# A change to a kernel

A Trainium2 kernel in raw Bass. Each change is traced through the code before it is run; then its result is given, and at the end why.

## The inputs

From the reference program:

~~~python
kernel_name = 'mk_adj_ffn_d1_adj_r2_cd6fce'
_drawn_inputs = setup_inputs
def setup_inputs(seed: int=0):
    np.random.seed(seed)
    _w = jnp.asarray
    def _rec_inputs():
        import jax
        import jax.numpy as jnp
        _gk = jax.random.key(seed)
        x = -0.0005207 + 1.001 * jax.random.normal(jax.random.fold_in(_gk, 1), (1354, 128), jnp.float32)
        _a = jax.random.bernoulli(jax.random.fold_in(_gk, 2), 0.0118168, (1354, 1354))
        adj = _a.astype(jnp.int32)
        return (x, adj)
    x, adj = _rec_inputs()
    def _L0_gnn_setup():
        import jax, jax.numpy as jnp
        import numpy as np
        NEG_INF = -9000000000000000.0
        key = jax.random.key(seed)
        k1, k2, k3 = jax.random.split(key, 3)
        N, D = (4096, 128)
        h = jax.random.normal(k1, (N, D), dtype=jnp.float32)
        adj = jax.random.randint(k2, (N, N), 0, 2, dtype=jnp.int32)
        a = jax.random.normal(k3, (2 * D, 1), dtype=jnp.float32) * 0.1
        return {'h': h, 'adj': adj, 'a': a}
    _L0_gnn_all = _L0_gnn_setup()
    _L0_gnn_in = {k: v for k, v in _L0_gnn_all.items() if k in ('a',)}
    del _L0_gnn_all
    def _L0_ffn_setup():
        import jax, jax.numpy as jnp
        import numpy as np
        D_IN, D_HID, D_OUT = (128, 256, 128)
        N_EXPERTS, TOP_K = (64, 2)
        B, S = (8, 2048)
        key = jax.random.key(seed)
        ks = jax.random.split(key, 8)
        scale_in = 1.0 / np.sqrt(D_IN)
        scale_hid = 1.0 / np.sqrt(D_HID)
        return {'x': jax.random.normal(ks[0], (B, S, D_IN), dtype=jnp.float32), 'Wr': jax.random.uniform(ks[1], (D_IN, N_EXPERTS), jnp.float32, -scale_in, scale_in), 'br': jax.random.uniform(ks[2], (N_EXPERTS,), jnp.float32, -scale_in, scale_in), 'W1': jax.random.uniform(ks[3], (N_EXPERTS, D_IN, D_HID), jnp.float32, -scale_in, scale_in), 'b1': jax.random.uniform(ks[4], (N_EXPERTS, D_HID), jnp.float32, -scale_in, scale_in), 'W2': jax.random.uniform(ks[5], (N_EXPERTS, D_HID, D_OUT), jnp.float32, -scale_hid, scale_hid), 'b2': jax.random.uniform(ks[6], (N_EXPERTS, D_OUT), jnp.float32, -scale_hid, scale_hid)}
    _L0_ffn_all = _L0_ffn_setup()
    _L0_ffn_in = {k: v for k, v in _L0_ffn_all.items() if k in ('Wr', 'br', 'W1', 'b1', 'W2', 'b2')}
    del _L0_ffn_all
    return {'x': x, 'adj': adj, 'L0_gnn_a': _L0_gnn_in['a'], 'L0_ffn_Wr': _L0_ffn_in['Wr'], 'L0_ffn_br': _L0_ffn_in['br'], 'L0_ffn_W1': _L0_ffn_in['W1'], 'L0_ffn_b1': _L0_ffn_in['b1'], 'L0_ffn_W2': _L0_ffn_in['W2'], 'L0_ffn_b2': _L0_ffn_in['b2']}
def setup_inputs(seed=0):
    import zlib
    import numpy as np
    out = dict(_drawn_inputs(seed))
    spreads = {}
    factors = {'L0_ffn_b1': 4.105}
    for name, (base, spread) in spreads.items():
        noise = np.random.default_rng([zlib.crc32(name.encode()), seed]).standard_normal(out[name].shape)
        drawn = base * np.exp(spread * noise) if base else spread * noise
        out[name] = jnp.asarray(drawn.astype(out[name].dtype))
    for name, factor in factors.items():
        out[name] = (out[name] * factor).astype(out[name].dtype)
    return out
~~~

## The kernel

This version passes the check below. Parts that the changes do not touch are left out, as marked.

~~~python
from contextlib import ExitStack
import concourse.bass as bass
from concourse import mybir
F32 = mybir.dt.float32
BF16 = mybir.dt.bfloat16
I32 = mybir.dt.int32
U32 = mybir.dt.uint32
ALU = mybir.AluOpType
ACT = mybir.ActivationFunctionType
AX_X = mybir.AxisListType.X
P = 128
BANK = 512
# ... lines 13 to 19 stand in the diff
WINDOWS = 4
FLUSH_AT = (9, 12, 15, 18, 21)
FLUSHES = len(FLUSH_AT)
class Steps:
    def __init__(self, eng, sem):
        self.eng, self.sem, self.n = eng, sem, 0
    def clear(self):
        self.eng.sem_clear(self.sem)
        self.n = 0
    def tick(self, ins):
        self.n += 1
        ins.then_inc(self.sem, 1)
        return self.n
    def after(self, n):
        self.eng.wait_ge(self.sem, n)
    def link(self, ins):
        self.after(self.tick(ins))
def gat_moe(nc, x, adj, a, Wr, br, W1, b1, W2, b2, out):
    N, D = x.shape
    E, _, H = W1.shape
    HC = H // P
    NT = -(-N // P)
    LAST = N - P * (NT - 1)
    NP = NT * P
    R = 2 * N
    RT = -(-R // P)
    RLAST = R - P * (RT - 1)
    WMAX = -(-N // CAP)
# ... lines 48 to 53 stand in the diff
        def sb(name, shape, dt=F32):
            return ctx.enter_context(nc.sbuf_tensor(name, shape, dt))
        def sem(name):
            return ctx.enter_context(nc.semaphore(name))
        banks = [ctx.enter_context(nc.psum_tensor(f"bank{i}", [P, BANK], F32)) for i in range(8)]
        pt_bank, o_bank, xh2T_bank, c_bank = banks[0:3], banks[4:6], banks[6], banks[7]
        rp_bank, off_bank = banks[6], banks[3]
        rank_banks = ((banks[2], 0, 8), (banks[1], 8, NT))
        gT_banks, bias_banks = (banks[0], banks[4], banks[0]), (banks[5], banks[6], banks[4])
        x_bank, h_bank, y_bank, back_bank = banks[0:2], banks[2:4], banks[4:6], banks[6:8]
        xh2_dram = nc.dram_tensor("xh2_rows", [N, D], F32, kind="Internal").ap()
        y_dram = nc.dram_tensor("expert_rows", [2 * NP, D], F32, kind="Internal").ap()
        x_sb = sb("x_sb", [P, NT, D])
        a2_sb = sb("a2_sb", [P, 1])
        a1_bc = sb("a1_bc", [P, D])
        w1_terms = sb("w1_terms", [P, 2, D])
        Wr_sb = sb("Wr_sb", [P, E])
        br_bc = sb("br_bc", [P, E])
        b1_sb = sb("b1_sb", [E, H])
        b2_sb = sb("b2_sb", [E, D])
        identf = sb("identf", [P, P])
        before = sb("before", [P, P], BF16)
        ones_bf = sb("ones_bf", [P, P], BF16)
        ones_f = sb("ones_f", [P, P])
        iota_e = sb("iota_e", [P, E])
        iota_p = sb("iota_p", [P, P])
# ... lines 80 to 87 left out
        rstd = sb("rstd", [P, NT])
        hx = sb("hx", [P, NT, D + 1])
        hT = sb("hT", [P, NP])
        a2_bc = sb("a2_bc", [P, P])
        aw2_bc = sb("aw2_bc", [P, NP])
        w1s = sb("w1s", [P, NT])
        adj_sb = sb("adj_sb", [P, 2, N], I32)
        mask = sb("mask", [P, 2, N], BF16)
        low = sb("low", [P, 2, N])
        relu_s = sb("relu_s", [P, 2, NP])
        soft = sb("soft", [P, 2, NP])
        zmin = sb("zmin", [P, 2])
        pT = sb("pT", [P, 2, NT, P])
        rden = sb("rden", [P, 2])
        x1 = sb("x1", [P, NT, D])
        bn2 = sb("bn2", [P, 2, 6])
        mv2 = sb("mv2", [P, 2, 2])
        ve2 = sb("ve2", [P, 2])
        rstd2 = sb("rstd2", [P, 2])
        xh2 = sb("xh2", [P, 2, D])
        xh2T = sb("xh2T", [P, 2, P])
        logit = sb("logit", [P, NT, E])
        top8 = sb("top8", [P, NT, 8])
        idx8 = sb("idx8", [P, NT, 8], U32)
        exp2 = sb("exp2", [P, 2, NT])
        oh = sb("oh", [P, 2, NT, E], BF16)
# ... lines 114 to 128 stand in the diff
        dst_parts = sb("dst_parts", [P, 2, RT])
        dst_f = sb("dst_f", [P, RT])
        second = sb("second", [P, RT])
        src_i = sb("src_i", [P, RT], I32)
        dst_i = sb("dst_i", [P, RT], I32)
        offs = sb("offs", [1, E + 1])
        off_i = sb("off_i", [1, E], I32)
        last_off_i = sb("last_off_i", [1, E + 2], I32)
        guard = sb("guard", [1, 2 * E])
        most = sb("most", [1, 1])
        general_i = sb("general_i", [1, 1], I32)
        window_at = sb("window_at", [1, E, WMAX])
        window_i = sb("window_i", [1, E * WMAX], I32)
        ge = sb("ge", [P, NT])
        gden = sb("gden", [P, NT])
        gate = sb("gate", [P, 2, NT])
        gate_rest = sb("gate_rest", [P, 2, NT])
        gate_parts = sb("gate_parts", [P, 3, 2, NT], BF16)
# ... lines 147 to 166 stand in the diff
        a2_in = sem("a2_in")
        adj_in = [sem(f"adj_in{i}") for i in range(2)]
        ident_ready = sem("ident_ready")
        filled = sem("filled")
        stats_ready = sem("stats_ready")
        rstd_ready = sem("rstd_ready")
        h_ready = sem("h_ready")
        hT_ps = sem("hT_ps")
        hT_ready = sem("hT_ready")
        w1_ready = sem("w1_ready")
        w2bc_ps = sem("w2bc_ps")
        w2bc_ready = sem("w2bc_ready")
        a2_ready = sem("a2_ready")
        b1T_ps = sem("b1T_ps")
        b1T_ready = sem("b1T_ready")
        mask_ready = sem("mask_ready")
        low_ready = sem("low_ready")
        first_low = sem("first_low")
        relu_ready = sem("relu_ready")
        z_ready = sem("z_ready")
        p_ready = sem("p_ready")
        pT_ps = sem("pT_ps")
        pT_act = sem("pT_act")
        pT_dve = sem("pT_dve")
        o_ps = sem("o_ps")
        xh2_ready = sem("xh2_ready")
# ... lines 193 to 202 left out
        rank_ps = sem("rank_ps")
        diff_ready = sem("diff_ready")
        gexp_ready = sem("gexp_ready")
        gates_ready = sem("gates_ready")
        gmat2_ready = sem("gmat2_ready")
        gate_parts_ready = sem("gate_parts_ready")
        tile_oh_ready = sem("tile_oh_ready")
        tok_oh_ready = sem("tok_oh_ready")
        col_ready = sem("col_ready")
        squares_ready = sem("squares_ready")
        act_col_oh_ready = sem("act_col_oh_ready")
        gate_oh_ready = sem("gate_oh_ready")
        gates_ps = sem("gates_ps")
        sorted_gate_ready = sem("sorted_gate_ready")
        picked_ready = sem("picked_ready")
        off_ps = sem("off_ps")
        off_ready = sem("off_ready")
        positions_ready = sem("positions_ready")
        guard_ready = sem("guard_ready")
        pos_oh_ready = sem("pos_oh_ready")
        dst_ps = sem("dst_ps")
        src_ready = sem("src_ready")
        dst_ready = sem("dst_ready")
        general_ready = sem("general_ready")
        windows_made = sem("windows_made")
# ... lines 228 to 234 stand in the diff
        h_ps = sem("h_ps")
        hid_ready = sem("hid_ready")
        y_ps = sem("y_ps")
        yT_ready = sem("yT_ready")
        staged = sem("staged")
        back_ps = sem("back_ps")
        rows_ready = sem("rows_ready")
        y_out = sem("y_out")
        g_w_in = [sem(f"g_w_in{i}") for i in range(2)]
        g_w_free = sem("g_w_free")
        g_window = sem("g_window")
        g_h_ps = sem("g_h_ps")
        g_hid = sem("g_hid")
        g_y_ps = sem("g_y_ps")
        g_yT = sem("g_yT")
        gT_ps = sem("gT_ps")
        gT_ready = sem("gT_ready")
        bias_ps = sem("bias_ps")
        bias_done = sem("bias_done")
        y2_in = [sem(f"y2_in{i}") for i in range(NCH + 1)]
        sums_done = [sem(f"sums_done{i}") for i in range(NCH + 1)]
        out_written = sem("out_written")
        dve_link = sem("dve_link")
        pool_link = sem("pool_link")
        const_made = sem("const_made")
        passed = sem("passed")
        ZEROS = 5
        LOADS = 4
        STEADY0, STEADY1 = 3, 7
# ... lines 264 to 274 stand in the diff
        def chunk_tiles(c):
            return list(range(c * TPC, min((c + 1) * TPC, NT)))
        def attention_steps(eng, step, steps=None):
            for t in range(-3, STEADY0):
                step(t, t % 2)
            with eng.Fori(STEADY0 // 2, STEADY1 // 2) as i:
                if steps:
                    steps.clear()
                step(i * 2 + 1, 1)
                step(i * 2 + 2, 0)
            if steps:
                steps.clear()
            for t in range(STEADY1, NT + 2):
                step(t, t % 2)
        def has(u):
            return not isinstance(u, int) or 0 <= u < NT
        def needs(eng, semaphore, value):
            if not isinstance(value, int) or value > 0:
                eng.wait_ge(semaphore, value)
        def wait_apart(eng, semaphore, value):
            eng.wait_ge(semaphore, value)
            if not isinstance(value, int):
                eng.sem_inc(passed, 1)
        def tiles3(buf, k, n):
            return buf[:, 0:k * P].rearrange("p (t c) -> p t c", c=P)[:, :, 0:n]
# ... lines 300 to 304 left out
        class Positions:
            def __init__(self, eng):
                self.eng, self.loads, self.values = eng, 0, []
            def load(self, table, n=UNROLL):
# ... lines 309 to 314 left out
        def tiles_for(e):
            return min(-(-CAP * (e + 1) // P), RT)
        def tiles_ahead(e):
            return min(tiles_for(e + 3), e + 3)
        def expert_steps(step):
            def run(eng):
                for e in range(2 * UNROLL):
                    step(e, e % UNROLL, e // UNROLL)
                with eng.Fori(2, ITERS) as it:
                    for k in range(UNROLL):
                        step(it * UNROLL + k, k, it)
                step(E, 0, ITERS)
                step(E + 1, 1, ITERS)
            return run
        assert tiles_for(2 * UNROLL - 1) == RT and FLUSHES * (ITERS - 1) < RT
        def flush_tile(e, k, it):
            back = k + UNROLL in FLUSH_AT
            if not back and k not in FLUSH_AT:
                return None
            j = FLUSH_AT.index(k + UNROLL * back)
            m = (it - back) * FLUSHES + j
            return None if isinstance(e, int) and (m < 0 or e >= E) else (m, j % 2)
        STAGED0 = FLUSHES * 2 - sum(s >= UNROLL for s in FLUSH_AT)
        assert SLOPE * (E - 1) - SLACK >= P * (FLUSHES * (ITERS - 1) + sum(s < UNROLL for s in FLUSH_AT) + 1)
        LEFT = [m for m in range(RT) if m // FLUSHES * UNROLL + FLUSH_AT[m % FLUSHES] >= E]
        rows_of_sorted = lambda m: RLAST if isinstance(m, int) and m == RT - 1 else P
        def by_choice(buf):
            return buf[:, :, :, :].rearrange("p k t m -> p (k t) m")
        block = ctx.enter_context(nc.Block())
        @block.sync
        def _(sp):
            for c in range(NCH):
                ts = [t for t in chunk_tiles(c) if rows_of(t) == P]
                sp.dma_start(x_sb[:, ts[0]:ts[-1] + 1, :],
                             x[P * ts[0]:P * (ts[-1] + 1), :].rearrange("(t p) d -> p t d", p=P)).then_inc(x_in[c], 16)
                if c == NCH - 1:
# ... lines 351 to 357 stand in the diff
                             W2[bass.ds(e0, 2), :, :].rearrange("e (c p) d -> p (e c) d", p=P)).then_inc(w_in[pair], 16)
            def step(t, par):
                q = (par + 1) % 2
                if has(t + 3) and not (isinstance(t, int) and t + 3 < 2):
                    n = rows_of(t + 3)
                    sp.wait_ge(mask_ready, t + 2)
# ... lines 364 to 370 stand in the diff
                    sp.dma_start(xh2_dram[bass.ds((t - 2) * P, n), :], xh2[0:n, par, :]).then_inc(xh2_out[par], 16)
# ... lines 372 to 378 stand in the diff
                        sp.wait_ge(g_w_free, i * 2 + u + 1)
                        sp.dma_start(w1_ring[:, u:u + 1, :],
                                     W1[bass.ds(i * 2 + u, 1), :, :].rearrange("e p h -> p e h")).then_inc(g_w_in[u], 16)
                        sp.dma_start(w2_ring[:, u:u + 1, :, :].rearrange("p e c d -> p (e c) d"),
# ... lines 383 to 392 stand in the diff
                for k in range(2):
                    sp.dma_start(y2[0:n, k, t0:t1, :], y_dram.rearrange("(k t p) d -> p k t d", k=2, p=P)[0:n, k, t0:t1, :]
                                 ).then_inc(y2_in[g], 16)
            for g, (t0, t1) in enumerate(SUMS):
                sp.wait_ge(sums_done[g], 1)
                n = rows_of(t0)
                sp.dma_start(out[t0 * P:t0 * P + (t1 - t0 - 1) * P + n, :].rearrange("(t p) d -> p t d", p=n),
                             x1[0:n, t0:t1, :]).then_inc(out_written, 16)
            sp.wait_ge(out_written, 16 * len(SUMS))
        @block.gpsimd
        def _(pool):
            steps = Steps(pool, pool_link)
            link = steps.link
            pool.memset(identf[:, :], 0.0).then_inc(filled, 1)
            pool.memset(ones_f[:, :], 1.0).then_inc(filled, 1)
            pool.memset(neg_half[:, :], -0.5).then_inc(filled, 1)
            pool.wait_ge(filled, 3)
            pool.affine_select(out=identf[:, :], in_=identf[:, :], compare_op=ALU.not_equal, fill=1.0, base=0,
                               pattern=[[-1, P]], channel_multiplier=1).then_inc(ident_ready, 1)
            for c in range(NCH):
                ts = slice(c * TPC, min((c + 1) * TPC, NT))
                pool.wait_ge(stats_ready, c + 1)
                link(pool.tensor_scalar(ve[:, ts], mv[:, ts, 1], EPS, None, ALU.add))
                pool.tensor_tensor(rstd[:, ts], ve[:, ts], neg_half[:, ts], ALU.pow).then_inc(rstd_ready, 1)
            pool.wait_ge(w2bc_ready, NCH)
            def gate_matrix(part):
# ... lines 419 to 421 left out
                link(pool.tensor_tensor(gmat[:, ts, :], oh[:, 0, ts, :], gate[:, 0, ts].unsqueeze(2).to_broadcast([P, n, E]),
                                        ALU.mult))
                pool.wait_ge(gmat2_ready, part + 1)
                pool.tensor_tensor(gmat[:, ts, :], gmat[:, ts, :], gmat2[:, ts, :], ALU.add).then_inc(gmat_ready, 1)
# ... lines 426 to 438 left out
            def more_constants():
                pool.affine_select(out=nowhere[:, :, :], in_=nowhere[:, :, :], compare_op=ALU.is_gt, fill=float(P * P),
                                   base=N, pattern=[[0, 2], [-P, NT]], channel_multiplier=-1).then_inc(const_made, 1)
                pool.iota(iota_p[:, :], [[1, P]], base=0, channel_multiplier=0,
# ... lines 443 to 445 left out
                pool.iota(tok_tile[:, :, :], [[NP, 2], [P, NT]], base=0, channel_multiplier=0,
# ... lines 447 to 449 left out
            def step(t, par):
                q = (par + 1) % 2
                if has(t + 2) and not (isinstance(t, int) and t == -2):
# ... lines 453 to 457 left out
                    pool.tensor_tensor(low[0:n, par, :], mask[0:n, par, :], aw2_bc[0:n, 0:N], ALU.add).then_inc(low_ready, 1)
# ... lines 459 to 467 left out
                if isinstance(t, int):
                    if t == NT + 1:
                        gate_matrix(0)
                    if t == STEADY1:
# ... lines 472 to 474 left out
                    if t in CHOICES and CHOICES[t].stop < NT:
                        ts = CHOICES[t]
# ... lines 477 to 495 left out
            pool.tensor_scalar(guard[:, 0:E], guard[:, 0:E], -float(CAP), None, ALU.add).then_inc(guard_ready, 1)
# ... lines 497 to 523 left out
            link(pool.tensor_tensor(x1[:, t0:t1, :], x1[:, t0:t1, :], y2[:, 0, t0:t1, :], ALU.add))
            pool.tensor_tensor(x1[:, t0:t1, :], x1[:, t0:t1, :], y2[:, 1, t0:t1, :], ALU.add).then_inc(sums_done[POOL_SUM], 1)
        @block.scalar
        def _(act):
            act.dma_start(a2_sb[:, :], a[D:2 * D, :], allow_slow_non_contiguous=True).then_inc(a2_in, 16)
            act.dma_start(a1_bc[:, :], a[0:D, :].rearrange("d o -> o d").to_broadcast([P, D])).then_inc(a1_in, 16)
# ... lines 530 to 533 left out
            for c in range(NCH):
                w = min(BANK, NP - c * BANK)
                act.wait_ge(hT_ps, c + 1)
                act.copy(hT[:, c * BANK:c * BANK + w], banks[c][:, 0:w]).then_inc(hT_ready, 1)
            for c in range(NCH):
                w = min(BANK, NP - c * BANK)
                act.wait_ge(w2bc_ps, c + 1)
                act.copy(aw2_bc[:, c * BANK:c * BANK + w], banks[3 + c][:, 0:w]).then_inc(w2bc_ready, 1)
# ... lines 542 to 545 left out
                last = act.activation(relu_s[:, 0, c * BANK:end], aw2_bc[:, c * BANK:end], ACT.Relu, bias=w1s[:, 0:1],
                                      scale=(1.0 - ALPHA) / ALPHA)
            last.then_inc(relu_ready, 1)
# ... lines 549 to 552 left out
            def second_gates(part):
                ts = PARTS[part][0]
                act.wait_ge(gates_ready, 2 * part + 2)
                for t in range(ts.start, ts.stop):
                    last = act.activation(gmat2[:, t, :], oh[:, 1, t, :], ACT.Copy, scale=gate[:, 1, t:t + 1])
                last.then_inc(gmat2_ready, 1)
            def transposed_gates(part):
                for c in PARTS[part][1]:
                    w = min(BANK, NP - c * BANK)
                    act.wait_ge(gT_ps, c + 1)
                    act.copy(gT[:, c * BANK:c * BANK + w], gT_banks[c][0:E, 0:w]).then_inc(gT_ready, 1)
            def step(t, par):
                n = rows_of(t)
                q = (par + 1) % 2
                def transposed(c):
# ... lines 568 to 570 left out
                    act.copy(pT[:, par, c * TPC:c * TPC + k, 0:n], tiles3(pt_bank[c], k, n)).then_inc(pT_act, 1)
# ... lines 572 to 574 left out
                    transposed(0)
                if has(t + 2) and not (isinstance(t, int) and t == -2):
                    m = rows_of(t + 2)
                    needs(act, z_ready, t + 1)
                    w1 = w1s[0:m, t + 2:t + 3] if isinstance(t, int) else w1s[:, bass.ds(t + 2, 1)]
                    act.activation(relu_s[0:m, par, 0:N], aw2_bc[0:m, 0:N], ACT.Relu, bias=w1,
                                   scale=(1.0 - ALPHA) / ALPHA).then_inc(relu_ready, 1)
                if has(t):
                    transposed(2)
                if has(t - 2):
                    m = rows_of(t - 2)
                    act.wait_ge(xh2T_ps, t - 1)
                    act.copy(xh2T[:, par, 0:m], xh2T_bank[:, 0:m]).then_inc(xh2T_ready, 1)
                if has(t + 1):
                    m = rows_of(t + 1)
                    act.wait_ge(z_ready, t + 2)
                    act.activation(soft[0:m, q, 0:N], soft[0:m, q, 0:N], ACT.Exp, bias=zmin[0:m, q:q + 1],
                                   scale=-1.0).then_inc(p_ready, 1)
                if isinstance(t, int) and t == NT + 1:
                    second_gates(0)
                if isinstance(t, int) and t == -1:
                    act.wait_ge(b1T_ps, 1)
                    act.copy(b1T[:, :, :], c_bank[:, 0:HC * E].rearrange("p (c e) -> p c e", c=HC)).then_inc(b1T_ready, 1)
            attention_steps(act, step)
            gate_exponent(1)
            transposed_gates(0)
# ... lines 601 to 611 stand in the diff
                act.copy(xT_sorted[:, m * P:(m + 1) * P], x_bank[m % 2][:, 0:P]).then_inc(xT_ready, 1)
            def rows(m, b):
                if isinstance(m, int) and m == 0:
                    act.wait_ge(sorted_gate_ready, 1)
                n = rows_of_sorted(m)
                act.wait_ge(back_ps, m + 1)
                dst = y_rows[0:n, m, :] if isinstance(m, int) else y_rows[:, bass.ds(m, 1), :].rearrange("p o d -> p (o d)")
                of_m = sorted_gate[0:n, m:m + 1] if isinstance(m, int) else sorted_gate[:, bass.ds(m, 1)]
                act.activation(dst, back_bank[b][0:n, 0:D], ACT.Copy, scale=of_m).then_inc(rows_ready, 1)
            first = Positions(act)
            def step(e, k, it):
                if k == 0 and not (isinstance(e, int) and e >= E):
                    first.load(off_i[0:1, bass.ds(e, UNROLL)])
                if isinstance(e, int) and e < 2 * UNROLL:
                    for m in range(tiles_for(e - 1) if e else 0, tiles_for(e)):
                        tokens(m)
                if not isinstance(e, int) or e < E:
                    if isinstance(e, int):
                        act.wait_ge(xT_ready, tiles_for(e))
                    if not isinstance(e, int) or e >= WINDOWS:
                        wait_apart(act, h_ps, e - WINDOWS + 1)
                    act.copy(xT[:, k % WINDOWS, :], xT_sorted[:, bass.ds(first[k], CAP)]).then_inc(window_ready, 1)
                if flush := flush_tile(e - 2, (k - 2) % UNROLL, it - (k < 2)):
                    rows(*flush)
            act.wait_ge(positions_ready, 2)
            general = take_general(act)
            with act.If(general > 0):
# ... lines 639 to 642 left out
                with act.Fori(0, E) as e:
                    with act.Fori(0, WMAX) as w:
                        at = act.value_load(window_i[0:1, bass.ds(e * WMAX + w, 1)], min_val=0, max_val=R)
                        wait_apart(act, g_yT, e * WMAX + w)
                        act.copy(xT[:, 0, :], xT_sorted[:, bass.ds(at, CAP)]).then_inc(g_window, 1)
# ... lines 648 to 654 left out
        def _(pe):
            pe.wait_ge(ident_ready, 1)
            def h_transposed(c):
                pe.wait_ge(h_ready, c + 1)
                for t in chunk_tiles(c):
                    last = pe.transpose(banks[c][:, t % TPC * P:(t % TPC + 1) * P], hx[:, t, 0:D], identf[:, :])
                last.then_inc(hT_ps, 1)
            def w2_broadcast(c):
                w = min(BANK, NP - c * BANK)
                pe.wait_ge(hT_ready, c + 1)
                pe.matmul(banks[3 + c][:, 0:w], a2_bc[:, :], hT[:, c * BANK:c * BANK + w],
# ... lines 666 to 674 left out
            for c in range(HC):
                last = pe.transpose(c_bank[:, c * E:(c + 1) * E], b1_sb[:, c * P:(c + 1) * P], identf[0:E, 0:E])
            last.then_inc(b1T_ps, 1)
            pe.wait_ge(b1T_ready, 1)
            pe.wait_ge(zeros_ready, ZEROS)
            def step(t, par):
                n = rows_of(t)
                def transpose_p(c):
# ... lines 683 to 685 left out
                    for j in chunk_tiles(c):
                        o = j % TPC * P
                        last = pe.transpose(pt_bank[c][:, o:o + n], soft[0:n, par, j * P:(j + 1) * P], identf[0:n, 0:n])
                    last.then_inc(pT_ps, 1)
                def weigh(c):
# ... lines 691 to 693 left out
                    for j in chunk_tiles(c):
                        last = pe.matmul(o_bank[par][0:n, 0:D + 1], pT[:, par, j, 0:n], hx[:, j, :],
                                         start=(j == 0), stop=(j == NT - 1))
                    if c == NCH - 1:
                        last.then_inc(o_ps, 1)
# ... lines 699 to 717 left out
            def first_positions(ts):
                pe.wait_ge(oh_ready, ts.stop)
                for t in range(ts.start, ts.stop):
                    for k in range(2):
                        last = pe.matmul(off_bank[:, 0:E], ones_bf[:, :], less[:, k, t, :], start=(t == 0 and k == 0),
                                         stop=(t == NT - 1 and k == 1))
                return last
# ... lines 725 to 729 left out
            def transpose_gates(part):
                pe.wait_ge(gmat_ready, part + 1)
                for c in PARTS[part][1]:
                    for t in chunk_tiles(c):
                        last = pe.transpose(gT_banks[c][0:E, t % TPC * P:(t % TPC + 1) * P], gmat[:, t, :], identf[:, :])
                    last.then_inc(gT_ps, 1)
            def bias_rows(part):
                for c in PARTS[part][1]:
                    pe.wait_ge(gT_ready, c + 1)
                    for t in chunk_tiles(c):
                        last = pe.matmul(bias_banks[c][:, t % TPC * P:(t % TPC + 1) * P], gT[:, t * P:(t + 1) * P],
                                         b2_sb[:, :], start=True, stop=True)
                    last.then_inc(bias_ps, 1)
            pe.wait_ge(const_made, 7)
            for t in sorted(CHOICES)[:-1]:
                first_positions(CHOICES[t])
            pe.wait_ge(ohcum_ready, NT - 1)
            ranks(*rank_banks[0])
            first_positions(slice(NT - 1, NT)).then_inc(off_ps, 1)
# ... lines 749 to 753 left out
            for n, (k, t) in enumerate((k, t) for k in range(2) for t in range(NT)):
                if t == 0:
                    pe.wait_ge(pos_oh_ready, k + 1)
                if k == 1 and t == NT - ACT_TILES:
                    pe.wait_ge(act_col_oh_ready, 1)
                last = pe.matmul(c_bank[:, 0:2 * RT], col_oh[:, k, t, :], tok_oh[:, k, t, :, :],
                                 start=(n == 0), stop=(n == 2 * NT - 1))
            last.then_inc(dst_ps, 1)
# ... lines 762 to 767 left out
                pe.transpose(x_bank[m % 2][:, 0:P], xg[:, m % GSLOTS, :], identf[:, :]).then_inc(xT_ps, 1)
            def gates_by_position():
                pe.wait_ge(gate_oh_ready, 3)
                for n, (k, t) in enumerate((k, t) for k in range(2) for t in range(NT)):
                    last = pe.matmul(banks[3][:, 0:3 * RT], col_oh[:, k, t, :], gate_oh[:, k, t, :, :],
                                     start=(n == 0), stop=(n == 2 * NT - 1))
                last.then_inc(gates_ps, 1)
            def first_layer(s, w, hb):
                for c in range(HC):
                    last = pe.matmul(h_bank[hb][:, c * CAP:(c + 1) * CAP], w1_ring[:, s, c * P:(c + 1) * P], xT[:, w, :],
                                     start=True, stop=True)
                return last
            def second_layer(s, yb, slot):
                for c in range(HC):
                    last = pe.matmul(y_bank[yb][:, 0:CAP], w2_ring[:, s, c, :], hidden[:, slot, c, :],
                                     start=(c == 0), stop=(c == HC - 1))
                return last
            def rows(m, b, complete=None):
                n = rows_of_sorted(m)
                if complete is not None:
                    pe.wait_ge(yT_ready, complete)
                needs(pe, rows_ready, m - 1 if isinstance(m, int) and m > LEFT[0] else m)
                if isinstance(m, int):
                    src = yT_sorted[:, m * P:m * P + n]
                else:
# ... lines 793 to 816 stand in the diff
                if flush := flush_tile(e, k, it):
                    rows(*flush, complete=e - 3)
            with pe.If(general > 0):
                for m in range(RT):
                    tokens(m)
                pe.wait_ge(bias_done, BIASED)
                gates_by_position()
                pe.wait_ge(sorted_gate_ready, 1)
                with pe.Fori(0, E // 2) as i:
                    for u in range(2):
                        wait_apart(pe, g_w_in[u], (i + 1) * 32)
                        with pe.Fori(0, WMAX) as w:
                            n = (i * 2 + u) * WMAX + w + 1
                            pe.wait_ge(g_window, n)
                            first_layer(u, 0, 0).then_inc(g_h_ps, 1)
                            pe.wait_ge(g_hid, n * 2)
                            second_layer(u, 0, 0).then_inc(g_y_ps, 1)
                        pe.wait_ge(g_yT, (i * 2 + u + 1) * WMAX)
                        pe.sem_inc(g_w_free, 1)
                for m in range(RT):
                    rows(m, m % 2)
            with pe.Else():
                expert_steps(step)(pe)
                for m in LEFT:
                    rows(m, m % 2, E - 1 if m == LEFT[0] else E)
        @block.vector
        def _(dve):
# ... lines 844 to 849 left out
            dve.memset(hx[:, 0:NT - 1, D:D + 1], 1.0).then_inc(zeros_ready, 1)
            dve.memset(soft[:, :, N:NP], 0.0).then_inc(zeros_ready, 1)
            dve.wait_ge(zeros_ready, 4)
            dve.memset(hx[0:LAST, NT - 1, D:D + 1], 1.0).then_inc(zeros_ready, 1)
            def statistics(c):
                dve.wait_ge(x_in[c], 16 if c < NCH - 1 else 32)
                for t in chunk_tiles(c):
                    n = rows_of(t)
                    last = dve.bn_stats(bn[0:n, t, :], x_sb[0:n, t, :])
                link(last)
                for t in chunk_tiles(c):
                    n = rows_of(t)
                    last = dve.bn_aggr(mv[0:n, t, :], bn[0:n, t, :])
                last.then_inc(stats_ready, 1)
            def normalise(c):
                dve.wait_ge(rstd_ready, c + 1)
                for t in chunk_tiles(c):
                    n = rows_of(t)
                    last = dve.tensor_scalar(hx[0:n, t, 0:D], x_sb[0:n, t, :], mv[0:n, t, 0:1], rstd[0:n, t:t + 1],
                                             ALU.subtract, ALU.mult)
                last.then_inc(h_ready, 1)
# ... lines 871 to 876 left out
            dve.tensor_scalar(a2_bc[:, :], ones_f[:, :], a2_sb[:, 0:1], ALPHA, ALU.mult, ALU.mult).then_inc(a2_ready, 1)
# ... lines 878 to 881 left out
            for t in range(NT):
# ... lines 883 to 886 left out
                dve.tensor_tensor_reduce(out=w1_terms[0:n, t % 2, :], in0=hx[0:n, t, 0:D], in1=a1_bc[0:n, :], scale=1.0 - ALPHA,
# ... lines 888 to 901 left out
            def choose(ts):
# ... lines 903 to 907 left out
                for u in range(ts.start, ts.stop):
                    m = rows_of(u)
                    steps.after(n - (ts.stop - 1 - u))
                    last = dve.max_index(idx8[0:m, u, :], top8[0:m, u, :], logit[0:m, u, :])
                link(last)
# ... lines 913 to 926 left out
            def step(t, par):
# ... lines 928 to 931 left out
                if has(t + 1):
# ... lines 933 to 941 left out
                    dve.tensor_tensor_reduce(out=soft[0:m, q, 0:N], in0=relu_s[0:m, q, 0:N], in1=low[0:m, q, :],
                                             scale=-1.0, scalar=3e38, op0=ALU.add, op1=ALU.min,
                                             accum_out=zmin[0:m, q:q + 1]).then_inc(z_ready, 1)
                if has(t - 1):
                    u = rows_of(t - 1)
                    dve.wait_ge(o_ps, t)
                    divided = steps.tick(dve.reciprocal(rden[0:u, q:q + 1], o_bank[q][0:u, D:D + 1]))
                if has(t):
# ... lines 950 to 952 left out
                    dve.tensor_copy(pT[:, par, TPC:TPC + k, 0:n], tiles3(pt_bank[1], k, n)).then_inc(pT_dve, 1)
                if has(t - 1):
                    steps.after(divided)
                    summed = steps.tick(dve.scalar_tensor_tensor(tile(x1, t - 1, u), o_bank[q][0:u, 0:D], rden[0:u, q:q + 1],
                                                                 tile(x_sb, t - 1, u), ALU.mult, ALU.add))
                if has(t + 3):
# ... lines 959 to 963 left out
                    if isinstance(t, int) and t == -2:
                        dve.wait_ge(mask_ready, 1)
                        for c in range(NCH):
                            js = slice(c * BANK, min((c + 1) * BANK, N))
                            dve.wait_ge(w2bc_ready, c + 1)
                            last = dve.tensor_tensor(low[:, 0, js], mask[:, 0, js], aw2_bc[:, js], ALU.add)
                        last.then_inc(first_low, 1)
# ... lines 971 to 985 left out
                if isinstance(t, int) and t in CHOICES:
                    choose(CHOICES[t])
                if isinstance(t, int) and t == NT:
                    dve.wait_ge(oh_ready, CHOICES[t].stop)
# ... lines 990 to 998 left out
            for bank, t0, t1 in rank_banks:
                link(dve.tensor_tensor(rowno[:, t0:t1, :], bank[:, 0:(t1 - t0) * E].rearrange("p (t e) -> p t e", e=E),
                                       off_sb[:, :].unsqueeze(1).to_broadcast([P, t1 - t0, E]), ALU.add))
            def pick(k):
                dve.tensor_tensor(picked[:, k, :, :], oh[:, k, :, :], rowno[:, :, :], ALU.mult).then_inc(picked_ready, 1)
            gates(1, pick)
            dve.wait_ge(picked_ready, 2)
            link(dve.tensor_reduce(pos[:, :, :], picked[:, :, :, :], AX_X, ALU.add))
            link(dve.tensor_tensor(pos_i[:, :, :], pos[:, :, :], nowhere[:, :, :], ALU.add))
            link(dve.tensor_scalar(pos_col[:, :, :], pos_i[:, :, :], P - 1, None, ALU.bitwise_and))
            dve.tensor_scalar(minus_col[:, :], pos_col[:, 1, :], -1.0, None, ALU.mult).then_inc(col_ready, 1)
            link(dve.tensor_scalar(pos_tile[:, :, :], pos_i[:, :, :], P.bit_length() - 1, None, ALU.logical_shift_right))
            dve.tensor_tensor(by_choice(tile_oh), iota_p[:, 0:RT].unsqueeze(1).to_broadcast([P, 2 * NT, RT]),
                              pos_tile[:, :, :].rearrange("p k t -> p (k t)").unsqueeze(2).to_broadcast([P, 2 * NT, RT]),
                              ALU.is_equal).then_inc(tile_oh_ready, 1)
            for k, n in ((0, NT), (1, NT - ACT_TILES)):
                dve.tensor_tensor(col_oh[:, k, 0:n, :], iota_p[:, :].unsqueeze(1).to_broadcast([P, n, P]),
# ... lines 1016 to 1027 left out
            link(dve.tensor_scalar(second[:, :], dst_f[:, :], float(NP), -float(NP), ALU.is_ge, ALU.mult))
# ... lines 1029 to 1033 left out
            first.load(last_off_i[0:1, 0:UNROLL])
# ... lines 1035 to 1039 left out
            for c in range(NCH):
# ... lines 1041 to 1043 left out
                for t0, t1, m in [(full[0], full[-1] + 1, P)] + [(t, t + 1, LAST) for t in ts if t not in full]:
                    dve.tensor_tensor(x1[0:m, t0:t1, :], x1[0:m, t0:t1, :],
                                      bias_banks[c][0:m, (t0 - ts[0]) * D:(t1 - ts[0]) * D].rearrange("p (t d) -> p t d", d=D),
# ... lines 1047 to 1052 left out
            def bias_relu(e, hb, slot, done):
                for c in range(HC):
                    dve.tensor_scalar(hidden[:, slot, c, :], h_bank[hb][:, c * CAP:(c + 1) * CAP],
                                      b1T[:, c, bass.ds(e, 1)], 0.0, ALU.add, ALU.max).then_inc(done, 1)
            def step(e, k, it):
                if k == 0 and not (isinstance(e, int) and e == 0):
                    n = 2 if isinstance(e, int) and e == E else UNROLL
                    first.load(last_off_i[0:1, bass.ds(e, n)], n)
                if not isinstance(e, int) or e < E:
                    needs(dve, y_ps, e - 3)
                    dve.wait_ge(h_ps, e + 1)
                    bias_relu(e, k % 2, k % 4, hid_ready)
                if not isinstance(e, int) or e >= 2:
                    needs(dve, yT_ready, e - 2)
                    wait_apart(dve, y_ps, e - 1)
                    dve.tensor_copy(yT_sorted[:, bass.ds(first[k], CAP)], y_bank[k % 2][:, 0:CAP]).then_inc(yT_ready, 1)
                if not isinstance(e, int) and (flush := flush_tile(e + 2, k + 2, it)):
# ... lines 1070 to 1074 left out
            with dve.If(general > 0):
                for w in range(WMAX):
                    at = window_at[:, :, w]
                    dve.scalar_tensor_tensor(at, offs[:, 0:E], float(CAP * w), offs[:, 1:E + 1], ALU.add,
# ... lines 1079 to 1081 left out
                with dve.Fori(0, E) as e:
                    with dve.Fori(0, WMAX) as w:
# ... lines 1084 to 1088 left out
                        dve.tensor_copy(yT_sorted[:, bass.ds(at, CAP)], y_bank[0][:, 0:CAP]).then_inc(g_yT, 1)
            with dve.Else():
                expert_steps(step)(dve)
            for g, (t0, t1) in enumerate(SUMS):
# ... lines 1093 to 1099 left out
                link(dve.tensor_tensor(rows, rows, y2[0:m, 0, t0:t1, :], ALU.add))
                dve.tensor_tensor(rows, rows, y2[0:m, 1, t0:t1, :], ALU.add).then_inc(sums_done[g], 1)
# ... lines 1102 to 1118 left out
~~~

## The check

Each version is built for the chip and then run in the instruction-level simulator with its race detector on. The run must end, and the outputs must be finite and agree with the reference within bounds. A version can fail by a data race, a semaphore race, a deadlock, NaN or inf, wrong values, a read of memory that it has not written, or a refusal by the build. The simulator fills memory that was never written with NaN and refuses most reads of bytes that still belong to an earlier tile.

## Change 1, to the kernel above

~~~diff
--- before.py
+++ after.py
@@ -13,7 +13,7 @@
 BIG = 2.0 ** 53
 ALPHA = 0.2
 EPS = 1e-5
-CAP = 96
+CAP = 88
 UNROLL = 16
 PAIRS = UNROLL // 2
 GSLOTS = 8
@@ -48,6 +48,7 @@
     ITERS = E // UNROLL
     NCH = -(-NP // BANK)
     TPC = BANK // P
+    ACT_TILES = 5
     assert D == P and H == 2 * P and NT % 2 == 1 and E % UNROLL == 0 and NCH == 3
     ctx = ExitStack()
     with ctx:
@@ -114,15 +115,12 @@
         less = sb("less", [P, 2, NT, E], BF16)
         ohcum = sb("ohcum", [P, NT, E], BF16)
         ohsum = sb("ohsum", [P, NT, E], BF16)
-        rowno = sb("rowno", [P, NT, E])
-        picked = sb("picked", [P, 2, NT, E])
         off_sb = sb("off_sb", [P, E])
         pos = sb("pos", [P, 2, NT])
         pos_i = sb("pos_i", [P, 2, NT], I32)
         pos_tile = sb("pos_tile", [P, 2, NT], I32)
         pos_col = sb("pos_col", [P, 2, NT], I32)
         minus_col = sb("minus_col", [P, NT])
-        squares = sb("squares", [P, NT, P])
         tile_oh = sb("tile_oh", [P, 2, NT, RT], BF16)
         tok_oh = sb("tok_oh", [P, 2, NT, 2, RT], BF16)
         col_oh = sb("col_oh", [P, 2, NT, P], BF16)
@@ -147,20 +145,24 @@
         gate_oh = sb("gate_oh", [P, 2, NT, 3, RT], BF16)
         sorted_parts = sb("sorted_parts", [P, 3, RT])
         sorted_gate = sb("sorted_gate", [P, RT])
-        gmat = sb("gmat", [P, NT, E])
-        gmat2 = sb("gmat2", [P, NT, E])
-        gT = sb("gT", [E, NP])
         xg = sb("xg", [P, GSLOTS, D])
         xT = sb("xT", [P, WINDOWS, CAP])
         back_in = sb("back_in", [P, 2, P])
-        w1_ring = sb("w1_ring", [P, UNROLL, H])
-        w2_ring = sb("w2_ring", [P, UNROLL, HC, D])
+        w1_ring = sb("w1_ring", [P, 2 * UNROLL, H])
+        w2_ring = sb("w2_ring", [P, 2 * UNROLL, HC, D])
         b1T = sb("b1T", [P, HC, E])
         hidden = sb("hidden", [P, 4, HC, CAP])
         xT_sorted = pT.rearrange("p a t i -> p (a t i)")
         yT_sorted = soft.rearrange("p a j -> p (a j)")
         y_rows = relu_s.rearrange("p a j -> p (a j)")[:, 0:RT * D].rearrange("p (t d) -> p t d", d=D)
-        y2 = pT.rearrange("p a t i -> p a t i")
+        y2 = pT
+        low_room = low.rearrange("p a j -> p (a j)")
+        rowno = low_room[:, 0:NT * E].rearrange("p (t e) -> p t e", e=E)
+        picked = low_room[:, NT * E:3 * NT * E].rearrange("p (k t e) -> p k t e", k=2, e=E)
+        gmat = hT[:, 0:NT * E].rearrange("p (t e) -> p t e", e=E)
+        squares = hT[:, NT * E:NT * E + ACT_TILES * P].rearrange("p (t c) -> p t c", c=P)
+        gmat2 = xT_sorted[:, 0:NT * E].rearrange("p (t e) -> p t e", e=E)
+        gT = aw2_bc[0:E, :]
         x_in = [sem(f"x_in{i}") for i in range(NCH)]
         small_in = sem("small_in")
         a1_in = sem("a1_in")
@@ -228,7 +230,7 @@
         windows_ready = sem("windows_ready")
         gmat_ready = sem("gmat_ready")
         xg_in = [sem(f"xg_in{i}") for i in range(GSLOTS)]
-        w_in = [sem(f"w_in{i}") for i in range(PAIRS)]
+        w_in = [sem(f"w_in{i}") for i in range(2 * PAIRS)]
         xT_ps = sem("xT_ps")
         xT_ready = sem("xT_ready")
         window_ready = sem("window_ready")
@@ -264,11 +266,10 @@
         rows_of = lambda t: P if isinstance(t, int) and t < NT - 1 or not isinstance(t, int) else LAST
         SLOPE = -(-FLUSHES * P // UNROLL)
         SLACK = min(SLOPE * (s - 3) - P * (j + 1) for j, s in enumerate(FLUSH_AT))
-        CHOICES = {8: slice(0, 3), 9: slice(3, 6), 10: slice(6, 9), 11: slice(9, 10), 12: slice(10, 11)}
+        CHOICES = {8: slice(0, 5), 9: slice(5, 8), 11: slice(8, 10), 12: slice(10, 11)}
         assert NT == 11
         CONST = 12
         BIASED = NCH + 1
-        ACT_TILES = 5
         PARTS = ((slice(0, 2 * TPC), range(2)), (slice(2 * TPC, NT), range(2, NCH)))
         POOL_SUM = 1
         SUMS = [(0, 5), (5, 7), (7, NT - 1), (NT - 1, NT)]
@@ -351,7 +352,7 @@
                     sp.dma_start(x_sb[0:LAST, NT - 1, :], x[P * (NT - 1):N, :]).then_inc(x_in[c], 16)
             sp.dma_start(adj_sb[:, 0, :], adj[0:P, :]).then_inc(adj_in[0], 16)
             sp.dma_start(adj_sb[:, 1, :], adj[P:2 * P, :]).then_inc(adj_in[1], 16)
-            def load_weights(it, pair, e0):
+            def load_weights(pair, e0):
                 sp.dma_start(w1_ring[:, 2 * pair:2 * pair + 2, :],
                              W1[bass.ds(e0, 2), :, :].rearrange("e p h -> p e h")).then_inc(w_in[pair], 16)
                 sp.dma_start(w2_ring[:, 2 * pair:2 * pair + 2, :, :].rearrange("p e c d -> p (e c) d"),
@@ -364,7 +365,10 @@
                     sp.dma_start(adj_sb[0:n, q, :], adj[bass.ds((t + 3) * P, n), :]).then_inc(adj_in[q], 16)
                 if isinstance(t, int) and -1 <= t < 3:
                     for k in (2 * t + 2, 2 * t + 3):
-                        load_weights(0, k, 2 * k)
+                        load_weights(k, 2 * k)
+                if isinstance(t, int) and STEADY1 <= t < STEADY1 + 4:
+                    for k in (PAIRS + 2 * (t - STEADY1), PAIRS + 2 * (t - STEADY1) + 1):
+                        load_weights(k, 2 * k)
                 if has(t - 2):
                     sp.wait_ge(xh2_ready, t - 1)
                     n = rows_of(t - 2)
@@ -372,7 +376,7 @@
             attention_steps(sp, step)
             general = take_general(sp)
             with sp.If(general > 0):
-                for k in range(PAIRS):
+                for k in range(2 * PAIRS):
                     sp.wait_ge(w_in[k], 32)
                 with sp.Fori(0, E // 2) as i:
                     for u in range(2):
@@ -383,10 +387,10 @@
                                      W2[bass.ds(i * 2 + u, 1), :, :].rearrange("e (c p) d -> p (e c) d", p=P)
                                      ).then_inc(g_w_in[u], 16)
             with sp.Else():
-                with sp.Fori(0, ITERS - 1) as it:
+                for it in range(2, ITERS):
                     for k in range(PAIRS):
-                        sp.wait_ge(y_ps, it * UNROLL + 2 * k + 2)
-                        load_weights(None, k, (it + 1) * UNROLL + 2 * k)
+                        sp.wait_ge(y_ps, (it - 1 if it > 2 else 0) * UNROLL + 2 * k + 2)
+                        load_weights(k, it * UNROLL + 2 * k)
             sp.wait_ge(y_out, 16 * RT)
             for g, (t0, t1) in enumerate(SUMS):
                 n = rows_of(t0)
@@ -601,11 +605,12 @@
             second_gates(1)
             transposed_gates(1)
             act.wait_ge(col_ready, 1)
-            for t in range(NT - ACT_TILES, NT):
-                last = act.activation(squares[:, t, :], iota_p[:, :], ACT.Square, bias=minus_col[:, t:t + 1])
+            for i in range(ACT_TILES):
+                t = NT - ACT_TILES + i
+                last = act.activation(squares[:, i, :], iota_p[:, :], ACT.Square, bias=minus_col[:, t:t + 1])
             last.then_inc(squares_ready, 1)
             act.wait_ge(squares_ready, 1)
-            act.activation(col_oh[:, 1, NT - ACT_TILES:NT, :], squares[:, NT - ACT_TILES:NT, :], ACT.Relu, bias=ones_f[:, 0:1],
+            act.activation(col_oh[:, 1, NT - ACT_TILES:NT, :], squares[:, :, :], ACT.Relu, bias=ones_f[:, 0:1],
                            scale=-1.0).then_inc(act_col_oh_ready, 1)
             def tokens(m):
                 act.wait_ge(xT_ps, m + 1)
@@ -793,24 +798,29 @@
                     pe.wait_ge(staged, m - STAGED0 + 1)
                     src = back_in[:, b, :]
                 pe.transpose(back_bank[b][0:n, 0:D], src, identf[:, :]).then_inc(back_ps, 1)
+            def slot(e, k):
+                return e if isinstance(e, int) and e < 2 * UNROLL else k
             def step(e, k, it):
                 if isinstance(e, int) and e == 0:
                     for m in range(tiles_ahead(-1)):
                         tokens(m)
                     gates_by_position()
                 if not isinstance(e, int) or e < E:
-                    pe.wait_ge(w_in[k // 2], (it + 1) * 32)
+                    if isinstance(e, int):
+                        pe.wait_ge(w_in[e // 2], 32)
+                    else:
+                        pe.wait_ge(w_in[k // 2], it * 32)
                     needs(pe, hid_ready, 2 * (e - 1))
                     pe.wait_ge(window_ready, e + 1)
                     if isinstance(e, int) and e == 1:
                         pe.wait_ge(sorted_gate_ready, 1)
-                    first_layer(k, k % WINDOWS, k % 2).then_inc(h_ps, 1)
+                    first_layer(slot(e, k), k % WINDOWS, k % 2).then_inc(h_ps, 1)
                 if isinstance(e, int) and e == 2:
                     pe.wait_ge(bias_done, BIASED)
                 if not isinstance(e, int) or e >= 2:
                     pe.wait_ge(hid_ready, 2 * (e - 1))
                     needs(pe, yT_ready, e - 3)
-                    second_layer((k - 2) % UNROLL, k % 2, (k - 2) % 4).then_inc(y_ps, 1)
+                    second_layer(slot(e - 2, (k - 2) % UNROLL), k % 2, (k - 2) % 4).then_inc(y_ps, 1)
                 if isinstance(e, int) and e < 2 * UNROLL:
                     for m in range(tiles_ahead(e - 1), tiles_ahead(e)):
                         tokens(m)
~~~

### Trace

1. The diff, hunk by hunk.
- `CAP` goes from 96 to 88; this reaches `WMAX`, `xT`, `hidden`, `tiles_for` and every window copy.
- `ACT_TILES` is defined earlier.
- `rowno` and `picked` become views of `low`; `gmat` and `squares` views of `hT`; `gmat2` a view of `pT`; `gT` a view of `aw2_bc`.
- `w1_ring` and `w2_ring` grow to 32 slots, `w_in` to 16 semaphores.
- `CHOICES` is regrouped.
- SP loads pairs 8 to 15 at t = 7..10; the general path waits on 16 pairs; the reload loop becomes `for it in range(2, ITERS)`.
- `squares` is indexed by `i`.
- PE gets `slot(e, k)`, new `w_in` waits and new ring indices.

2. Constants. N=1354, NT=11, LAST=74, NP=1408, R=2708, RT=22, E=64, ITERS=4. `tiles_for(31)` = min(ceil(2816/128), 22) = 22, so that assertion holds, and 5*3=15 < 22. The SLOPE assertion does not use CAP: 40*63-80=2440 against 128*19=2432. A window starting at 2708 ends at 2796, inside 2816. WMAX becomes 16. `tiles_ahead(-1)` = 2 and the first window needs one tile, so ACT is fed.

3. Space. The rings add 32768 bytes per partition. The removed buffers give back 2816+5632+5632+2816+2816+5632=25344. `xT` and `hidden` give back 128+256; the two window tables add 512. Net growth is 7552 bytes. A tally of the large tensors: attention buffers up to `pT` about 90.9 KB, through `oh` about 105 KB, through `gate_oh` and `xg` about 138 KB, plus 65536 for rings and about 5 KB for the rest, near 208.5 thousand bytes. The Trainium skill's SBUF page gives about 208 KiB usable, 212992 bytes. Some small tensors are in omitted lines, so the sum is an estimate, but it does not show an overflow.

4. Is `low` free when `rowno` is written? 3*11*64=2112 floats fit in 2708. The last Pool write is tile 10, covered by `low_ready`; the last reader is DVE's `tensor_tensor_reduce`, whose `z_ready` leads through the exponent, weighing, choices and `rank_banks` to the DVE write. Closed by that chain.

5. `hT`: `gmat` takes columns 0..703 and `squares` 704..1343 of 1408. They are disjoint. PE's `w2_broadcast` was the reader; Pool passes `pool.wait_ge(w2bc_ready, NCH)`, and ACT waited `w2bc_ps` for all chunks. Closed.

6. `gmat2` lies in `pT` parity 0, the parity of tile 10. ACT writes it at t=12, after `act.wait_ge(xh2T_ps, t - 1)` = 11. Tile 10's transpose needs its `x1`, hence `o_ps` 11, after all reads of `pT`. Later `tokens(m)` overwrites these bytes. ACT has by then waited `gT_ps` 3 in `transposed_gates(1)`, whose PE transposes waited `gmat_ready` 2, issued by Pool's add that read `gmat2`. Closed both ways.

7. `gT` over `aw2_bc`: Pool's last read precedes `low_ready`, then `z_ready` 11, on which ACT waits at t=9. ACT writes `gT` after attention. Closed.

8. `CHOICES`: t=8 takes tiles 0..4, t=9 takes 5..7, t=11 takes 8..9, t=12 takes 10. The newest tile is never later than t-2, as it was with tile 8 at t=10. The wait at t=NT is still for 10. The body of the chooser is partly left out; the visible `steps.after` expression follows slice length.

9. Initial weights: t=-1..2 load k=0..7, t=7..10 load k=8..15, each with `load_weights(k, 2 * k)`. So slot s holds expert s for s=0..31, and each `w_in` is 32. For e<32 PE waits `w_in[e // 2]` for 32 and reads `slot(e, k)` = e. First layers match, and second layers for e=2..31 use slots 0..29.

10. Reloads. it=2, pair 0 waits `y_ps` 2; pair 7 waits `y_ps` 16 and puts experts 46 and 47 in slots 14 and 15, raising `w_in[7]` to 64. it=3 pair 7 waits `y_ps` 48 and loads 62 and 63. First layers in the Fori wait for it*32: 64, then 96. At it=2, k=0, expert 32 uses slot 0 after `w_in[0]` 64. That matches.

11. Second layer at the same first Fori trip. The call is `second_layer(slot(e - 2, (k - 2) % UNROLL), ...)` with it=2, k=0. The expert is 30, but `e - 2` is a runtime expression, so `slot` takes the `else k` branch and gives 14. Expert 30's W2 stands in slot 30. For k=1 expert 31 is read from slot 15 instead of 31. Can another line refill slot 14 with expert 30? No; the reload writes 46.

12. Is that read ordered with the DMA into slots 14 and 15? That DMA is issued once `y_ps` is 16. PE at e=32 has waited `w_in[7]` only for 32, in e=14 and 15, and `w_in[0]` for 64. Its first wait for `w_in[7]` 64 comes at e=46. SP issues pair 7's reload after pair 0's, so `w_in[0]` says nothing about pair 7. Neither `hid_ready` nor `yT_ready` derives from that DMA. The DMA write and the PE read of `w2_ring` slots 14 and 15 are unordered.

13. Middle and end. At it=3, k=0 expert 46 is in slot 14 and `w_in[7]` 64 has been waited: correct. At e=64 expert 62 is in slot 14 with `w_in[7]` 96 waited: correct. Only the crossing at 32 fails.

14. The faulty path is `pe.Else()`, taken only when no expert exceeds 88 rows; the mean is 2708/64, about 42, so it is likely. The general path uses its own slots 0 and 1 and would avoid this.

15. Weighing. The aliases close. The crossing from unrolled steps to the loop reads stale slots for experts 30 and 31. That would give wrong finite values, yet the same read races with the pair 7 reload on every schedule, and the race detector should meet it before any output comparison. The forecast is a data race on `w2_ring`.

Verdict before the run: it fails with a data race (chance of passing: 4 in 100).

### Result

The version failed with a data race.

~~~text
RaceCondition: Single-core race (core 0)
READ(w2_ring) without proper synchronization with prior op WRITE(w2_ring) that updates w_in7 to 64, but this READ only waited on w_in7 >= 32. The prior op is SDMA packets on HWDGE queue of SP (qSPDynamicHW) engines 0,1,2,3,4,5,6,7,8,9,10,11,12,13,14,15 (#73 on engine 0).
Prior Instruction I-244 :  SP DMACopy out=[dt.float32@w2_ring_set+3584:[[8192, 128], [128, 4], [1, 128]]] in=[dt.float32@in_L0_ffn_W2_dram_set+1507328:[[128, 128], [16384, 4], [1, 128]]] queue=qSPDynamicHW mode=Copy oob_is_err=True cce_op=AluOpType.bypass single_packet=False ant_dge_precooked=True  update:S[w_in7]+=16
Current Instruction I-2613 :  PE Matmult wait:S[yT_ready]>=R[PE_tmp_2610] out=[dt.float32@bank4_set:[[512, 128], [1, 88]]] in=[dt.float32@hidden_set+352:[[704, 128], [1, 88]], dt.float32@w2_ring_set+3584:[[8192, 128], [1, 128]]] start_tensor_calc=True stop_tensor_calc=False tile_size=(128, 128) tile_position=(0, 0) 
~~~

## Trying a fix

Steps 11 and 12 found it: `w2_ring` offset 3584 is slot 14 (14*256), written by the reload that lifts `w_in7` to 64, read after waiting 32. The crossing needs experts 30 and 31 in slots 14 and 15, and their reload after `y_ps` 32.

~~~diff
--- before.py
+++ after.py
@@ -314,4 +314,6 @@
             def __getitem__(self, k):
                 return self.values[k]
+        def home(pair):
+            return (pair + PAIRS) % (2 * PAIRS) if pair % PAIRS == PAIRS - 1 else pair
         def tiles_for(e):
             return min(-(-CAP * (e + 1) // P), RT)
@@ -366,8 +368,8 @@
                 if isinstance(t, int) and -1 <= t < 3:
                     for k in (2 * t + 2, 2 * t + 3):
-                        load_weights(k, 2 * k)
+                        load_weights(home(k), 2 * k)
                 if isinstance(t, int) and STEADY1 <= t < STEADY1 + 4:
                     for k in (PAIRS + 2 * (t - STEADY1), PAIRS + 2 * (t - STEADY1) + 1):
-                        load_weights(k, 2 * k)
+                        load_weights(home(k), 2 * k)
                 if has(t - 2):
                     sp.wait_ge(xh2_ready, t - 1)
@@ -390,5 +392,5 @@
                 for it in range(2, ITERS):
                     for k in range(PAIRS):
-                        sp.wait_ge(y_ps, (it - 1 if it > 2 else 0) * UNROLL + 2 * k + 2)
+                        sp.wait_ge(y_ps, (it - 1) * UNROLL + 2 * k + 2 if it > 2 else 2 * home(k) + 2)
                         load_weights(k, it * UNROLL + 2 * k)
             sp.wait_ge(y_out, 16 * RT)
@@ -800,5 +802,5 @@
                 pe.transpose(back_bank[b][0:n, 0:D], src, identf[:, :]).then_inc(back_ps, 1)
             def slot(e, k):
-                return e if isinstance(e, int) and e < 2 * UNROLL else k
+                return 2 * home(e // 2) + e % 2 if isinstance(e, int) and e < 2 * UNROLL else k
             def step(e, k, it):
                 if isinstance(e, int) and e == 0:
@@ -808,5 +810,5 @@
                 if not isinstance(e, int) or e < E:
                     if isinstance(e, int):
-                        pe.wait_ge(w_in[e // 2], 32)
+                        pe.wait_ge(w_in[home(e // 2)], 32)
                     else:
                         pe.wait_ge(w_in[k // 2], it * 32)
~~~

Experts 14 and 15 move to slots 30 and 31, experts 30 and 31 to slots 14 and 15, where the loop reads them. The pair 7 reload waits for `y_ps` 32, after both experts' last reads, and still precedes the next wait, for 34, so SP's order holds. Expert 46 waits for `w_in[7]` 64, whose reload needs only PE's step 33. Space is unchanged. The remaining risk is an aliasing fault in left-out lines or late in the kernel. Chance of passing: 87 in 100.

The patched version passed the check.

The run confirms that the version builds and passes with the patch; it was not run on a chip. The patch cures the fault: the loop now reads experts 30 and 31 from the slots that hold them, and their reload waits for those reads. Pair 7's first reload now waits for `y_ps` 32 instead of 16; the counts in the other reload waits are unchanged. No run tested the swap without the later reload wait.

## Why change 1 failed

By the code, a read of a ring slot needs that slot to hold the expert being served, and the wait must cover the load that put it there. Before the change, the ring had `UNROLL` slots. In unrolled and loop steps alike, the first layer read slot `k` after waiting for `w_in[k // 2]` at `(it + 1) * 32`, and the second layer, two steps later, read that same slot as `(k - 2) % UNROLL`.

A chip would be harmed: by the code, slot 14 never holds expert 30 in the failing version, so the weights are wrong under any timing.

The trace in hindsight. The forecast was right. Steps 11 and 12 decided it and hold: the runtime index names the wrong slot, and pair 7's reload is unordered with the read. The space tally in step 3 and the chooser in step 8 rested partly on left-out lines, and "it is likely" in step 14 was a guess. The first run settles two of these: the version built, so the larger rings fit, and the failing read lies in the `Else` path. The finite wrong values forecast for experts 30 and 31 were not seen, since the race was reported first. The patched version passed with the aliases of steps 4 to 7 untouched.

To carry over. When a ring is enlarged only for the unrolled steps before a loop, check the first loop trip for work that lags by a few steps: does its runtime index still name the slot that was filled, and was that slot's load waited for?
